# Ordering of dependent VectorE steps in the sparse-edge ranking: column totals, prefix hand-off and the predicated rank merge

A Trainium2 kernel in raw Bass, reviewed for correctness before it was run.

## The reference

~~~python
import numpy as np
import jax
import jax.numpy as jnp
def _softmax(x, axis=-1):
    return jax.nn.softmax(x, axis=axis)
def _gelu(x):
    return jax.nn.gelu(x, approximate=True)
def _silu(x):
    return jax.nn.silu(x)
def _sigmoid(x):
    return jax.nn.sigmoid(x)
def _layernorm(x, axis=-1, eps=1e-05):
    m = jnp.mean(x, axis=axis, keepdims=True)
    v = jnp.var(x, axis=axis, keepdims=True)
    return (x - m) / jnp.sqrt(v + eps)
def _scatter_add(tgt, idx, src, axis=0):
    return tgt.at[idx].add(src)
def _segment_sum(src, seg, n):
    return jax.ops.segment_sum(src, seg, n)
kernel_name = 'mk_gnn_preln_d1_gnn_r8_1a0c58'
def setup_inputs(seed: int=0):
    np.random.seed(seed)
    _w = jnp.asarray
    def _rec_inputs():
        import jax
        import jax.numpy as jnp
        _gk = jax.random.key(seed)
        x = -0.0003713 + 1 * jax.random.normal(jax.random.fold_in(_gk, 1), (12500, 128), jnp.float32)
        _s = jax.random.randint(jax.random.fold_in(_gk, 2), (100000,), 0, 12500, jnp.int32)
        _d = jax.random.randint(jax.random.fold_in(_gk, 3), (100000,), 0, 12500, jnp.int32)
        _loop = jnp.arange(12500, dtype=jnp.int32)
        src = jnp.concatenate([_s, _d, _loop])
        dst = jnp.concatenate([_d, _s, _loop])
        _o = jnp.argsort(dst, stable=True)
        src = src[_o]
        dst = dst[_o]
        return (x, src, dst)
    x, src, dst = _rec_inputs()
    def _L0_gnn_setup():
        import jax, jax.numpy as jnp
        import numpy as np
        N_NODES = 12500
        N_EDGES = 75000
        H = 128
        NUM_STEPS = 5
        key = jax.random.key(seed)
        ks = jax.random.split(key, 8)
        s = 0.05
        return {'x': jax.random.normal(ks[0], (N_NODES, H), dtype=jnp.float32), 'edge_index': jax.random.randint(ks[1], (2, N_EDGES), 0, N_NODES, dtype=jnp.int64), 'W_msg': jax.random.normal(ks[2], (H, H), dtype=jnp.float32) * s, 'b_msg': jax.random.normal(ks[3], (H,), dtype=jnp.float32) * s, 'W_ih': jax.random.normal(ks[4], (3 * H, H), dtype=jnp.float32) * s, 'W_hh': jax.random.normal(ks[5], (3 * H, H), dtype=jnp.float32) * s, 'b_ih': jax.random.normal(ks[6], (3 * H,), dtype=jnp.float32) * s, 'b_hh': jax.random.normal(ks[7], (3 * H,), dtype=jnp.float32) * s}
    _L0_gnn_all = _L0_gnn_setup()
    _L0_gnn_in = {k: v for k, v in _L0_gnn_all.items() if k in ('W_msg', 'b_msg', 'W_ih', 'W_hh', 'b_ih', 'b_hh')}
    del _L0_gnn_all
    return {'x': x, 'src': src, 'dst': dst, 'L0_gnn_W_msg': _L0_gnn_in['W_msg'], 'L0_gnn_b_msg': _L0_gnn_in['b_msg'], 'L0_gnn_W_ih': _L0_gnn_in['W_ih'], 'L0_gnn_W_hh': _L0_gnn_in['W_hh'], 'L0_gnn_b_ih': _L0_gnn_in['b_ih'], 'L0_gnn_b_hh': _L0_gnn_in['b_hh']}
def reference(x, src, dst, L0_gnn_W_msg, L0_gnn_b_msg, L0_gnn_W_ih, L0_gnn_W_hh, L0_gnn_b_ih, L0_gnn_b_hh):
    import jax
    import jax.numpy as jnp
    def _L0_gnn_ref(x, edge_index, W_msg, b_msg, W_ih, W_hh, b_ih, b_hh):
        import jax, jax.numpy as jnp
        import numpy as np
        N_NODES = 12500
        N_EDGES = 75000
        H = 128
        NUM_STEPS = 5
        num_nodes = x.shape[0]
        row, col = (edge_index[0], edge_index[1])
        def step(h, _):
            messages = h[col] @ W_msg.T + b_msg
            agg = jax.ops.segment_sum(messages, row, num_segments=num_nodes)
            gi = agg @ W_ih.T + b_ih
            gh = h @ W_hh.T + b_hh
            i_r, i_z, i_n = jnp.split(gi, 3, axis=-1)
            h_r, h_z, h_n = jnp.split(gh, 3, axis=-1)
            r = jax.nn.sigmoid(i_r + h_r)
            z = jax.nn.sigmoid(i_z + h_z)
            n = jnp.tanh(i_n + r * h_n)
            h_new = (1.0 - z) * n + z * h
            return (h_new, None)
        h, _ = jax.lax.scan(step, x, None, length=NUM_STEPS)
        return h
    edge_index = jnp.stack([src, dst])
    h = jnp.maximum(_layernorm(x, axis=-1), 0.0)
    x = x + _L0_gnn_ref(h, edge_index, L0_gnn_W_msg, L0_gnn_b_msg, L0_gnn_W_ih, L0_gnn_W_hh, L0_gnn_b_ih, L0_gnn_b_hh)
    return x
_drawn_inputs = setup_inputs
def setup_inputs(seed=0):
    import zlib
    import numpy as np
    out = dict(_drawn_inputs(seed))
    spreads = {}
    factors = {}
    for name, (base, spread) in spreads.items():
        noise = np.random.default_rng([zlib.crc32(name.encode()), seed]).standard_normal(out[name].shape)
        drawn = base * np.exp(spread * noise) if base else spread * noise
        out[name] = jnp.asarray(drawn.astype(out[name].dtype))
    for name, factor in factors.items():
        out[name] = (out[name] * factor).astype(out[name].dtype)
    return out
~~~

## The kernel before

This version failed with a data race:

~~~text
RaceCondition: Single-core race (core 0)
WRITE(f_work) without proper synchronization with prior op READ(f_work) which is DVE instruction #169, but this WRITE is only synchronized with DVE instructions through #168.
Prior Instruction I-23192 : DVE TensorScalarPtr wait:S[fast_dve_step]>=74 out=[dt.float32@f_picked_set:[[100, 128], [1, 100]]] in=[dt.float32@f_ident_set:[[128, 128], [1, 50], [64, 2]], dt.float32@f_work_set+1311:[[8704, 128], [1, 1]]] op0=AluOpType.mult reverse0=False op1=AluOpType.bypass reverse1=False apply_transpose=False is_tensor_scalar_addr=False is_scalar_tensor_tensor=False is_tensor_tensor_scan=False negate_second_output=False  update:S[fast_counts_ready]++1
Current Instruction I-23193 : DVE TensorTensor out=[dt.float32@f_work_set+656:[[8704, 128], [1, 656]]] in=[dt.float32@f_work_set+656:[[8704, 128], [1, 656]], dt.float32@f_work_set:[[8704, 128], [1, 656]]] op=AluOpType.subtract  update:S[fast_dve_step]++1
~~~

Parts that the change does not touch are left out, as marked.

~~~python
from contextlib import ExitStack
import concourse.bass as bass
from concourse import mybir
ALU = mybir.AluOpType
ACT = mybir.ActivationFunctionType
AX_X = mybir.AxisListType.X
F32 = mybir.dt.float32
F16 = mybir.dt.float16
BF16 = mybir.dt.bfloat16
F8 = mybir.dt.float8e4
F8W = mybir.dt.float8e5
I32 = mybir.dt.int32
U16 = mybir.dt.uint16
U8 = mybir.dt.uint8
P = 128
STEPS = 5
CHUNK = 512
GROUP = 4
ISETS = 4
PRIME = ISETS // 2
OHR = 4 * GROUP
SCALE = 2048.0
HOT = 16.0
ONE8 = 56
EPS = 1e-5
SC_HALF = 8
NO_NODE = 1023
PAST = 16383
HOT_LOW = 0x3C
HOT_UP = 0x6C
def build_fast(nc, ctx, flag_out, x, src, dst, W_msg, b_msg, W_ih, W_hh, b_ih, b_hh, out):
    N, H = x.shape
    E = src.shape[0]
    assert H == P
    NCH = -(-N // CHUNK)
    NPAD = NCH * CHUNK
    WIN = P
    HALF = CHUNK // 2
    NKEY = -(-N // HALF)
    NWIN = 4 * NCH
    assert WIN < N - (NCH - 1) * CHUNK < HALF and NKEY == 2 * NCH - 1
    K = E // (P - 3)
    ROWS = E // K
# ... lines 44 to 48 left out
    GJ = 5
    GK = T1 // GJ
    CODES = GJ * NCH
    assert GK * GJ == T1 and CODES <= P
    NO_CODE = 200.0
    WLEN = 1216
    UNITS = 6
    UT = T1 // UNITS
    assert UT == 2 * GJ
    PITCH = (CODES + GJ) * CHUNK
    K2 = 656
    T2 = N - N1
    NA, NB, NC = NCH - 1 - C1, 1, C1
    RANGES = {"A": [(0, 7), (6, 15), (13, 22), (20, 29)], "B": [(0, 7), (6, 12)], "C": [(0, 6), (5, 13), (11, 19), (17, 25)]}
    TILES = {cls: r[-1][1] + 1 for cls, r in RANGES.items()}
    TA, TB, TC = TILES["A"], TILES["B"], TILES["C"]
    FIELD = 4096
    assert max(TA, TC) * P < FIELD and FIELD * FIELD <= 2 ** 24
    COL_B = NA * TA
    COL_C = COL_B + TB
    T2C = COL_C + NC * TC
    T2P = T2C + K2
    SET = 4
    SETS = {cls: -(-n // SET) for cls, n in TILES.items()}
    RING = 8
    assert SETS == {"A": 8, "B": 4, "C": 7} and NA % 2 == 1 and NC % 2 == 1
    NT = -(-N // P)
    TD = NT - T1
    NFULL = (N - N1) // P
    NREM = N - N1 - NFULL * P
    BATCH = 8
    BODY = 6
    NBATCH = GK * P // BATCH
    PAIRS = BATCH // 2
    assert NBATCH % BODY == 0 and (PAIRS * BODY) % 3 == 0
    rec_dram = nc.dram_tensor("fast_rec", (P * T2P, 1), I32, kind="Internal").ap()
    hrows = nc.dram_tensor("fast_hrows", (2 * NPAD, 2 * H), F16, kind="Internal").ap()
    adj = nc.dram_tensor("fast_adj", (GK * P, PITCH), U8, kind="Internal").ap()
    deg_dram = nc.dram_tensor("fast_deg", (NCH, CHUNK), F32, kind="Internal").ap()
    steps_only = {}
    def sem(name):
        return ctx.enter_context(nc.semaphore("fast_" + name))
    def step_sem(name, shared=None):
        handle = ctx.enter_context(nc.semaphore(name))
        steps_only[shared or name] = handle
        return handle
    with ExitStack() as mem:
        def sb(name, shape, dt):
            return mem.enter_context(nc.sbuf_tensor("f_" + name, shape, dt))
        def psum(name, shape, dt):
            return mem.enter_context(nc.psum_tensor("f_" + name, shape, dt))
# ... lines 100 to 115 left out
        AW = T1 * CHUNK // 4
        a_u8 = ring[:, 0:AW].bitcast(U8)
        a_f8 = ring[:, 0:AW].bitcast(F8)
        G = ring[:, AW:AW + RING * SET * P].bitcast(F16)
        OH = ring[:, AW + RING * SET * P:AW + 2 * RING * SET * P].bitcast(F16)
# ... lines 121 to 124 left out
        RW = 3 * BATCH * CHUNK // 4
# ... lines 126 to 128 left out
        LW = RW + 3 * BATCH * P // 2
# ... lines 130 to 147 left out
        KEYS_HR = T1 * 2 * H * 2 // K2
# ... lines 149 to 217 left out
        base_col = sb("base_col", [P, 1], F32)
        by_window = ident[:].rearrange("p (u w) -> p w u", u=2)[:, 0:NWIN // 2, :]
        total = sb("total", [P, NWIN], F32)
        cum = sb("cum", [P, NWIN], F32)
        begin = sb("begin", [P, NWIN], F32)
        picked = sb("picked", [P, NWIN], F32)
        least = sb("least", [P, NWIN], F32)
        most = sb("most", [P, NWIN], F32)
# ... lines 226 to 258 left out
        groups_loaded = sem("groups_loaded")
        counts_ready = sem("counts_ready")
        prefix_ready = sem("prefix_ready")
        slots_ready = sem("slots_ready")
# ... lines 263 to 265 left out
        ranked = sem("ranked")
        rank_taken = sem("rank_taken")
        scattered = [sem(f"scattered_{a}") for a in range(4)]
        centred = sem("centred")
# ... lines 270 to 306 left out
        a_loaded = [step_sem(f"a_loaded_{i}", b) for i, b in enumerate(
            ("consts_ready", "dve_step", "counts_ready", "prefix_ready", "mask_step", "rank_step"))]
        dense_done = step_sem("dense_done", "sets_done")
        hr_loaded = [step_sem(f"hr_loaded_{i}", b) for i, b in enumerate(
# ... lines 311 to 343 left out
        X_PIECES = [[dense_piece(x, 0, T1)], other_pieces(x)]
        THIRD = T1 // 3
        X_FINAL = [other_pieces(x)] + [[dense_piece(x, a * THIRD, (a + 1) * THIRD)] for a in range(3)]
        OUT_FINAL = [other_pieces(out)] + [[dense_piece(out, a * THIRD, (a + 1) * THIRD)] for a in range(3)]
        FIN_QUADS = [-(-TD // 4), THIRD // 4, THIRD // 4, THIRD // 4]
        LN_HALF = [(0, T1), (T1, NT)]
        FIN_ORDER = list(range(T1 // 4, -(-NT // 4))) + list(range(T1 // 4))
        QUADS = [list(range(n, min(n + 4, NT))) for n in range(0, NT, 4)]
# ... lines 352 to 632 left out
        def _(pe):
# ... lines 634 to 663 left out
            mm.then_inc(columns_counted, 1)
            pe.wait_ge(counts_ready, 1)
            pe.matmul(ps_m[:, 0:NWIN], lhsT=ones_f[:], rhs=picked[:], start=True, stop=True).then_inc(prefix_ready, 1)
            pe.wait_ge(columns_ready, 1)
            pe.sem_inc(rank_taken, 3)
            for w in range(NKEY):
                pe.wait_ge(rank_taken, w + 1)
                for b in range(2):
                    pe.matmul(two_banks(pairs[w % 3])[:, b, :], lhsT=upto_h[:], rhs=two(hot_of(w))[:, b, :], start=True, stop=False)
# ... lines 673 to 722 left out
            with pe.If(fast > 0):
# ... lines 724 to 745 left out
                W = [slice(g * P, (g + 1) * P) for g in range(3)]
# ... lines 747 to 819 left out
        def _(dve):
# ... lines 821 to 843 left out
            nc.vector.tensor_scalar(last_f[:], ones_f[:], small[:, 0:1], None, ALU.mult)
            nc.vector.tensor_scalar(nodeq[:], iota_f[:, 0:GK + 1], float(GJ), small[:, 1:2], ALU.mult, ALU.add)
            nc.vector.tensor_scalar(firsts[:], sel_f, 0.0, None, ALU.is_ge)
            link(nc.vector.tensor_scalar(sel_f, sel_f, float(GJ), 1.0 / HOT, ALU.is_lt, ALU.mult))
            nc.vector.tensor_tensor(sel[:], sel_f, firsts[:], ALU.mult)
            nc.vector.tensor_scalar(upto_h[:], iota_f[:], part_f[:, 0:1], None, ALU.is_ge)
            nc.vector.scalar_tensor_tensor(out=pick_h[:], in0=ident[:, P // 2:P], scalar=float(FIELD), in1=ident[:, 0:P // 2],
                                           op0=ALU.mult, op1=ALU.add)
            link(nc.vector.memset(rows_h[:], 0.0))
            nc.vector.memset(rows_h[:, NKEY - 1:NKEY - 1 + P // 2 + 1:P // 2], 1.0)
            link(nc.vector.memset(least[:], -1.0))
            link(nc.vector.memset(most[:], float(E)))
            spans = {"C": (0, NC), "A": (NC, NA), "B": (NCH - 1, 1)}
            for cls, (first, chunks) in spans.items():
                for j, (_, b) in enumerate(RANGES[cls]):
                    at = slice(4 * first + j, 4 * (first + chunks - 1) + j + 1, 4)
                    nc.vector.memset(most[:, at], float((b + 1) * P))
                    if j + 1 < len(RANGES[cls]):
                        nc.vector.memset(least[:, at], float(RANGES[cls][j + 1][0] * P))
            dve.drain().then_inc(consts_ready, 1)
            dve.wait_ge(dst_loaded, 32)
            link(nc.vector.tensor_copy(small[:, 2:3], dfull[:, 0:1]))
            nc.vector.tensor_scalar(firsts[:], ident[:], small[:, 2:3], None, ALU.mult).then_inc(firsts_ready, 1)
            link(nc.vector.tensor_tensor(blk_f, dfull[:, 0:K], dfull[:, 1:K + 1], ALU.subtract))
            link(nc.vector.tensor_reduce(bad[:, 0:1], blk_f, AX_X, ALU.max))
            dve.wait_ge(pe_search, 1)
            link(nc.vector.tensor_scalar(junk[:, 0:P], ps_m[:, 0:P], nodeq[:, 0:1], 0.0, ALU.is_lt, ALU.add, accum_out=small[:, 3:4]))
            link(nc.vector.tensor_scalar(small[:, 3:4], small[:, 3:4], -1.0, 0.0, ALU.add, ALU.max))
            link(nc.vector.tensor_copy(smalli[:, 0:1], small[:, 3:4]))
            dve.sem_inc(dve_search, 1)
            def centre(half):
                first, last = LN_HALF[half]
                xs = xbuf[:, first:last, :]
                dve.wait_ge(x_loaded[half], 16 * len(X_PIECES[half]))
                link(nc.vector.tensor_reduce(lnm[:, 0, first:last], xs, AX_X, ALU.add))
                link(nc.vector.tensor_scalar(lnm[:, 0, first:last], lnm[:, 0, first:last], 1.0 / H, None, ALU.mult))
                nc.vector.tensor_tensor(xs, xs, lnm[:, 0, first:last].unsqueeze(2).to_broadcast([P, last - first, H]), ALU.subtract
                                        ).then_inc(centred, 1)
            def normalise(half):
                first, last = LN_HALF[half]
                xs = xbuf[:, first:last, :]
                dve.wait_ge(squared, half + 1)
                link(nc.vector.tensor_reduce(lnm[:, 1, first:last], hT[:, first * P:last * P].rearrange("p (t k) -> p t k", k=P), AX_X, ALU.add))
                nc.vector.tensor_scalar(lnm[:, 1, first:last], lnm[:, 1, first:last], 1.0 / H, EPS, ALU.mult, ALU.add).then_inc(var_ready, 1)
                dve.wait_ge(std_ready, half + 1)
                link(nc.vector.reciprocal(lnm[:, 2, first:last], lnm[:, 2, first:last]))
                nc.vector.scalar_tensor_tensor(out=xs, in0=xs, scalar=0.0, in1=lnm[:, 2, first:last].unsqueeze(2).to_broadcast([P, last - first, H]),
                                               op0=ALU.max, op1=ALU.mult).then_inc(ln_ready, 1)
            def low(half):
                first, last = LN_HALF[half]
                to = hr if half == 0 else lnrow
                dve.wait_ge(hi_ready, half + 1)
                nc.vector.scalar_tensor_tensor(out=to[:, :, H:2 * H], in0=xbuf[:, first:last, :], scalar=SCALE, in1=to[:, :, 0:H],
                                               op0=ALU.mult, op1=ALU.subtract).then_inc(lo_ready, 1)
            dve.wait_ge(blk_loaded, 16)
            link(nc.vector.tensor_scalar(junk, blk, nodeq[:, 0:1], 0.0, ALU.is_lt, ALU.add, accum_out=small[:, 4:5]))
            link(nc.vector.scalar_tensor_tensor(out=gs[:, 0:1], in0=small[:, 3:4], scalar=float(K), in1=small[:, 4:5], op0=ALU.mult, op1=ALU.add))
            link(nc.vector.tensor_scalar(small[:, 5:6], gs[:, 0:1], float(E - WLEN), None, ALU.min))
            link(nc.vector.tensor_copy(smalli[:, 1:2], small[:, 5:6]))
            dve.sem_inc(dve_search, 1)
            centre(0)
            dve.wait_ge(dwin_loaded, 16)
            for k in range(1, GK + 1):
                link(nc.vector.tensor_scalar(junk[:, 0:WLEN], dwin, nodeq[:, k:k + 1], 0.0, ALU.is_lt, ALU.add, accum_out=gc[:, k:k + 1]))
            link(nc.vector.tensor_scalar(gs[:, 1:GK + 1], gc[:, 1:GK + 1], small[:, 5:6], None, ALU.add))
            dve.drain().then_inc(firsts_ready, 1)
            nc.vector.tensor_scalar(bad[:, 2:3], gc[:, GK:GK + 1], -(WLEN - 0.5), None, ALU.add)
            link(nc.vector.tensor_tensor(gc[:, 0:GK], gs[:, 1:GK + 1], gs[:, 0:GK], ALU.subtract))
            link(nc.vector.tensor_reduce(bad[:, 1:2], gc[:, 0:GK], AX_X, ALU.max))
            link(nc.vector.tensor_scalar(bad[:, 1:2], bad[:, 1:2], -float(P), None, ALU.add))
            link(nc.vector.tensor_scalar(gc[:, 0:GK], gs[:, 0:GK], float(E - P), None, ALU.min))
            link(nc.vector.tensor_copy(gidx[:], gc[:, 0:GK]))
            dve.wait_ge(pe_search, 2)
            link(nc.vector.tensor_copy(small[:, 6:7], ps_m[:, 0:1]))
            nc.vector.tensor_scalar(bad[:, 3:4], small[:, 6:7], -1.0, float(E - P * K2), ALU.mult, ALU.add)
            link(nc.vector.scalar_tensor_tensor(out=small[:, 7:8], in0=part_f[:], scalar=float(K2), in1=small[:, 6:7], op0=ALU.mult, op1=ALU.add))
            link(nc.vector.tensor_scalar(small[:, 8:9], small[:, 7:8], float(E - K2), None, ALU.min))
            link(nc.vector.tensor_tensor(small[:, 9:10], small[:, 7:8], small[:, 8:9], ALU.subtract))
            link(nc.vector.tensor_copy(smalli[:, 2:3], small[:, 8:9]))
            dve.sem_inc(dve_search, 1)
            centre(1)
            def positions(node, f, q, a, i):
                link(nc.vector.tensor_copy(f, node))
                link(nc.vector.tensor_scalar(i, f, 1.0 / T1, 0.5 / T1 - 0.5, ALU.mult, ALU.add))
                link(nc.vector.tensor_copy(q, i))
                link(nc.vector.scalar_tensor_tensor(out=a, in0=q, scalar=-float(T1), in1=f, op0=ALU.mult, op1=ALU.add))
                over = i.bitcast(F32)
                link(nc.vector.tensor_scalar(over, a, float(T1), None, ALU.is_ge))
                link(nc.vector.scalar_tensor_tensor(out=a, in0=over, scalar=-float(T1), in1=a, op0=ALU.mult, op1=ALU.add))
                link(nc.vector.tensor_tensor(q, q, over, ALU.add))
                link(nc.vector.scalar_tensor_tensor(out=a, in0=a, scalar=float(P), in1=q, op0=ALU.mult, op1=ALU.add))
                beyond = i.bitcast(U16)[:, 0:f.shape[1]]
                link(nc.vector.tensor_scalar(beyond, f, float(N1), None, ALU.is_ge))
                link(nc.vector.copy_predicated(a, beyond, f))
                link(nc.vector.tensor_copy(i, a))
            jf = jj.bitcast(F32)
            b_f, b_q, b_a = (work[:, v * K2:(v + 1) * K2].bitcast(F32) for v in range(3))
            link(nc.vector.tensor_copy(jf, jj))
            link(nc.vector.tensor_scalar(jf, jf, small[:, 9:10], 99.0, ALU.is_lt, ALU.mult))
            link(nc.vector.tensor_scalar(past, jf, 0.0, None, ALU.is_gt))
            dve.wait_ge(list_loaded, 32)
            positions(d2s, b_f, b_q, b_a, d2s)
            tmp_i = b_q.bitcast(I32)
            link(nc.vector.tensor_scalar(tmp_i, d2s, HALF.bit_length() - 1, None, ALU.logical_shift_right))
            link(nc.vector.tensor_tensor(key_b, tmp_i, jf, ALU.add))
            link(nc.vector.tensor_scalar(tmp_i, d2s, WIN.bit_length() - 1, None, ALU.logical_shift_right))
            link(nc.vector.tensor_scalar(tmp_i, tmp_i, 1, None, ALU.bitwise_and))
            link(nc.vector.tensor_copy(upper, tmp_i))
            link(nc.vector.tensor_scalar(val_b, tmp_i, float(HOT_UP - HOT_LOW), float(HOT_LOW), ALU.mult, ALU.add))
            link(nc.vector.tensor_scalar(tmp_i, d2s, CHUNK - 1, None, ALU.bitwise_and))
            link(nc.vector.tensor_scalar(d2d, d2d, -float(N1), None, ALU.add))
            link(nc.vector.scalar_tensor_tensor(out=rec, in0=d2d, scalar=10, in1=tmp_i, op0=ALU.logical_shift_left, op1=ALU.bitwise_or))
            dve.drain()
            for w in range(NKEY):
                nc.vector.scalar_tensor_tensor(out=hot_of(w).bitcast(U8), in0=key_b, scalar=float(w), in1=val_b, op0=ALU.is_equal, op1=ALU.mult
                                               ).then_inc(hots_ready, 1)
            link(nc.vector.tensor_scalar(tmp_i, d2s, CHUNK.bit_length() - 1, None, ALU.logical_shift_right))
            link(nc.vector.tensor_scalar(mask, tmp_i, float(NC), None, ALU.is_ge))
            link(nc.vector.tensor_scalar(chunk_at, tmp_i, float(TC * P), float(COL_C * P - 1), ALU.mult, ALU.add))
            link(nc.vector.tensor_scalar(b_f, tmp_i, float(TA * P), -float(NC * TA * P + 1), ALU.mult, ALU.add))
            link(nc.vector.copy_predicated(chunk_at, mask, b_f))
            col_up = b_a.bitcast(I32)
            col_cnt, col_cum = b_f, b_q
            dve.wait_ge(columns_counted, 1)
            link(nc.vector.tensor_scalar(two(col_up), two_banks(ps_a), 1.0 / FIELD, 0.5 / FIELD - 0.5, ALU.mult, ALU.add))
            nc.vector.scalar_tensor_tensor(out=two(col_cnt[0:P // 2, :]), in0=two(col_up[0:P // 2, :]), scalar=-float(FIELD),
                                           in1=two_banks(ps_a)[0:P // 2], op0=ALU.mult, op1=ALU.add)
            nc.vector.tensor_copy(col_cnt[P // 2:P, :], col_up[P // 2:P, :])
            dve.drain()
            link(nc.vector.tensor_tensor_scan(col_cum, col_cnt, col_cnt, 0.0, ALU.add, ALU.max))
            nc.vector.tensor_scalar(picked[:].rearrange("p (w u) -> p w u", u=2), by_window, col_cum[:, K2 - 1:K2], None, ALU.mult
                                    ).then_inc(counts_ready, 1)
            link(nc.vector.tensor_tensor(col_cum, col_cum, col_cnt, ALU.subtract))
            def by_chunk(t):
                return t.rearrange("p (c j) -> p c j", j=4)
            dve.wait_ge(prefix_ready, 1)
            link(nc.vector.tensor_copy(total[:], ps_m[:, 0:NWIN]))
            link(nc.vector.tensor_tensor_scan(cum[:], total[:], total[:], 0.0, ALU.add, ALU.max))
            link(nc.vector.tensor_tensor(begin[:], cum[:], total[:], ALU.subtract))
            first_of = by_chunk(begin[:])[:, :, 0:1].to_broadcast([P, NCH, 4])
            link(nc.vector.tensor_tensor(by_chunk(cum[:]), by_chunk(cum[:]), first_of, ALU.subtract))
            link(nc.vector.tensor_tensor(begin[:], cum[:], total[:], ALU.subtract))
            link(nc.vector.tensor_tensor(picked[:].rearrange("p (w u) -> p w u", u=2), begin[:].rearrange("p (w u) -> p w u", u=2),
                                         by_window, ALU.mult))
            link(nc.vector.tensor_reduce(base_col[:], picked[:], AX_X, ALU.add))
            link(nc.vector.tensor_scalar(base_col[:], base_col[:], -float(FIELD // 2), None, ALU.add))
            nc.vector.tensor_scalar(col_pre, col_cum, base_col[:, 0:1], float(FIELD // 2 - 1 - P), ALU.add, ALU.min).then_inc(columns_ready, 1)
            link(nc.vector.tensor_tensor(most[:], cum[:], most[:], ALU.subtract))
            link(nc.vector.tensor_tensor(least[:], least[:], cum[:], ALU.subtract))
            link(nc.vector.tensor_tensor(most[:], most[:], least[:], ALU.max))
            nc.vector.tensor_reduce(bad[:, 4:5], most[:], AX_X, ALU.max)
            pos = b_a
            count_i = b_f.bitcast(I32)
            for w in range(NKEY):
                dve.wait_ge(ranked, w + 1)
                nc.vector.copy_predicated(two(pos), two(hot_of(w).bitcast(U8)), two_banks(pairs[w % 3])).then_inc(rank_taken, 1)
            dve.drain()
            for part in (slice(0, K2 // 2), slice(K2 // 2, K2)):
                link(nc.vector.tensor_scalar(tmp_i[:, part], pos[:, part], float((FIELD // 2) * (FIELD + 1)), None, ALU.add))
                link(nc.vector.tensor_scalar(count_i[:, part], tmp_i[:, part], FIELD - 1, None, ALU.bitwise_and))
                link(nc.vector.tensor_copy(pos[:, part], count_i[:, part]))
                link(nc.vector.tensor_scalar(count_i[:, part], tmp_i[:, part], FIELD.bit_length() - 1, FIELD - 1,
                                             ALU.logical_shift_right, ALU.bitwise_and))
                link(nc.vector.tensor_copy(b_q[:, part], count_i[:, part]))
                link(nc.vector.copy_predicated(pos[:, part], upper[:, part], b_q[:, part]))
                link(nc.vector.scalar_tensor_tensor(out=pos[:, part], in0=pos[:, part], scalar=1.0, in1=chunk_at[:, part],
                                                    op0=ALU.max, op1=ALU.add))
                link(nc.vector.tensor_copy(b_f[:, part], pos_i[:, part]))
                link(nc.vector.copy_predicated(pos[:, part], past[:, part], b_f[:, part]))
                link(nc.vector.tensor_copy(pos_i[:, part], pos[:, part]))
                link(nc.vector.tensor_scalar(tmp_i[:, part], pos_i[:, part], 7, None, ALU.logical_shift_right))
                link(nc.vector.tensor_scalar(pos_i[:, part], pos_i[:, part], P - 1, None, ALU.bitwise_and))
                link(nc.vector.scalar_tensor_tensor(out=pos[:, part], in0=pos_i[:, part], scalar=float(T2P), in1=tmp_i[:, part],
                                                    op0=ALU.mult, op1=ALU.add))
                link(nc.vector.tensor_copy(pos_i[:, part], pos[:, part]))
                dve.sem_inc(slots_ready, 1)
            normalise(0)
            normalise(1)
            low(0)
            low(1)
            g_f, g_q, g_a = (work[:, v * GK * P:(v + 1) * GK * P].bitcast(F32) for v in range(3))
            dve.wait_ge(groups_loaded, 16 * 2 * GK)
            positions(sg, g_f, g_q, g_a, sg)
            link(nc.vector.tensor_scalar(g_q.bitcast(I32), sg, CHUNK - 1, None, ALU.bitwise_and))
            link(nc.vector.tensor_copy(g_a, g_q.bitcast(I32)))
            dve.drain().then_inc(codes_ready, 1)
            link(nc.vector.tensor_scalar(sg, sg, CHUNK.bit_length() - 1, None, ALU.logical_shift_right))
            link(nc.vector.tensor_tensor(g_f.rearrange("p (k e) -> p k e", e=P), dg.rearrange("p (k e) -> p k e", e=P),
                                         nodeq[:, 0:GK].unsqueeze(2).to_broadcast([P, GK, P]), ALU.subtract))
            link(nc.vector.tensor_scalar(g_f, g_f, -1.0, float(GJ), ALU.max, ALU.min))
            link(nc.vector.scalar_tensor_tensor(out=g_q, in0=sg, scalar=float(GJ), in1=g_f, op0=ALU.mult, op1=ALU.add))
            g_t = dg.bitcast(F32)
            link(nc.vector.tensor_scalar(g_t, g_f, 0.0, NO_CODE, ALU.is_lt, ALU.mult))
            link(nc.vector.tensor_tensor(g_q, g_q, g_t, ALU.add))
            link(nc.vector.tensor_scalar(g_t, g_f, float(GJ), NO_CODE, ALU.is_ge, ALU.mult))
            link(nc.vector.tensor_tensor(g_q, g_q, g_t, ALU.add))
            dve.drain().then_inc(codes_ready, 1)
            dve.wait_ge(w_copied, 2)
            nc.vector.tensor_tensor(bsum[:], bih_sb[:], bhh_sb[:], ALU.add)
            dve.wait_ge(codes_copied, 2 * (GK // 4))
            link(nc.vector.tensor_copy(pairT_i, locT))
            link(nc.vector.tensor_scalar(byteT.bitcast(I32), pairT_i, 1, None, ALU.bitwise_and))
            link(nc.vector.tensor_scalar(byteT, byteT.bitcast(I32), float(ONE8 * 255), float(ONE8), ALU.mult, ALU.add))
            link(nc.vector.tensor_scalar(pairT_i, pairT_i, 1, None, ALU.logical_shift_right))
            link(nc.vector.tensor_copy(pairT, pairT_i))
            dve.wait_ge(ln_stored, 16)
            link(nc.vector.tensor_copy(ps_m[:, 0:CHUNK // 2], iota_h[:].bitcast(F32)))
            with dve.Fori(0, NBATCH // BODY) as i:
                for b in range(BODY):
                    slot = b % 3
                    col = i * (BODY * BATCH) + b * BATCH
                    dve.wait_ge(pair_built, i * (BODY * PAIRS) + b * PAIRS + 1)
                    nc.vector.tensor_tensor(
                        hot_l[:, slot * BATCH * P:(slot + 1) * BATCH * P].rearrange("p (g c) -> p g c", c=P),
                        iota_p[:, 0:P].unsqueeze(1).to_broadcast([P, BATCH, P]),
                        codeT[:, bass.ds(col, BATCH)].unsqueeze(2).to_broadcast([P, BATCH, P]), ALU.is_equal)
                    for v in range(BATCH):
                        m = slot * BATCH + v
                        ins = nc.vector.tensor_scalar(hot_rw[:, m * HALF:(m + 1) * HALF], iota_p[:, 0:HALF], pairT[:, bass.ds(col + v, 1)],
                                                      byteT[:, bass.ds(col + v, 1)], ALU.is_equal, ALU.mult)
                        if v % 2 == 1:
                            ins.then_inc(hot_ready, 1)
            dve.wait_ge(deg_summed, 1)
            link(nc.vector.tensor_copy(deg1, ps_deg[:]))
            nc.vector.tensor_reduce(bad[:, 7:8], ps_deg[:], AX_X, ALU.add)
            link(nc.vector.tensor_reduce(bad[:, 5:6], ps_deg[:], AX_X, ALU.max))
            link(nc.vector.tensor_scalar(bad[:, 5:6], bad[:, 5:6], -2048.0, None, ALU.add))
            dve.drain().then_inc(deg1_ready, 1)
            dve.sem_inc(bad_ready, 1)
            dve.wait_ge(bad_summed, 1)
            link(nc.vector.tensor_tensor(small[:, 10:11], ps_m[:, 0:1], small[:, 6:7], ALU.subtract))
            link(nc.vector.tensor_tensor(bad[:, 6:7], small[:, 10:11], small[:, 10:11], ALU.mult))
            link(nc.vector.memset(bad[:, 7:8], 0.0))
            link(nc.vector.tensor_scalar(bad[:], bad[:], 0.0, None, ALU.max))
            dve.drain().then_inc(bad_ready, 1)
            dve.wait_ge(bad_summed, 2)
            link(nc.vector.tensor_reduce(small[:, 11:12], ps_m[:, 0:8], AX_X, ALU.add))
            nc.vector.tensor_scalar(flag_sb[0:1, :], small[0:1, 11:12], 0.0, None, ALU.is_le).then_inc(flag_ready, 1)
            dve.wait_ge(rec_loaded, 16)
            dve.wait_ge(deg_stored, 16)
            link(nc.vector.tensor_scalar(idx_tab[:, 0:T2C], rec_sb, 10, None, ALU.logical_shift_right))
            link(nc.vector.tensor_scalar(idx_tab[:, 0:T2C], idx_tab[:, 0:T2C], float(N1), None, ALU.add))
            link(nc.vector.tensor_scalar(rec_sb, rec_sb, NO_NODE, None, ALU.bitwise_and))
            link(nc.vector.tensor_copy(loc, rec_sb))
            for cls, at, chunks in (("A", 0, NA), ("B", COL_B, NB), ("C", COL_C, NC)):
                tiles = loc[:, at:at + chunks * TILES[cls]].rearrange("p (c t) -> p c t", t=TILES[cls])
                for j in range(1, len(RANGES[cls])):
                    part = tiles[:, :, RANGES[cls][j - 1][1] + 1:RANGES[cls][j][1] + 1]
                    nc.vector.tensor_scalar(part, part, -float(j * WIN), None, ALU.add)
            link(nc.vector.tensor_scalar(idx_tab[:, T2C:2 * T2C], idx_tab[:, 0:T2C], float(NPAD), None, ALU.add))
            dve.drain().then_inc(tables_ready, 1)
            fast = dve.value_load(flag_sb[0:1, 0:1], min_val=0, max_val=1)
            with dve.If(fast > 0):
                dve.sem_inc(h_ready, 1)
                def update(n, c):
                    h_c = hT[:, bass.ds(c * CHUNK, CHUNK)]
                    dve.wait_ge(gates_done, n + 1)
                    dve.wait_ge(deg_loaded, n * 16)
                    dve.sem_inc(dve_turns, 1)
                    nc.vector.scalar_tensor_tensor(out=r_sb, in0=deg[:], scalar=bias_c[:, 0:1], in1=ps_r,
                                                   op0=ALU.mult, op1=ALU.add).then_inc(pre_ready, 1)
                    nc.vector.scalar_tensor_tensor(out=z_sb, in0=deg[:], scalar=bias_c[:, 1:2], in1=ps_z,
                                                   op0=ALU.mult, op1=ALU.add).then_inc(pre_ready, 1)
                    nc.vector.scalar_tensor_tensor(out=n_sb, in0=deg[:], scalar=bias_c[:, 2:3], in1=ps_in,
                                                   op0=ALU.mult, op1=ALU.add).then_inc(in_done, 1)
                    dve.wait_ge(rz_ready, n)
                    nc.vector.scalar_tensor_tensor(out=t_sb, in0=ps_hn, scalar=bhh_sb[:, 2:3], in1=r_sb,
                                                   op0=ALU.add, op1=ALU.mult).then_inc(t_done, 1)
                    dve.wait_ge(in_done, n)
                    dve.wait_ge(t_done, n)
                    nc.vector.tensor_tensor(t_sb, n_sb, t_sb, ALU.add).then_inc(t2_ready, 1)
                    dve.wait_ge(n_ready, n)
                    nc.vector.tensor_tensor(t_sb, h_c, n_sb, ALU.subtract).then_inc(upd_step, 1)
                    dve.wait_ge(upd_step, n * 4 - 3)
                    nc.vector.tensor_tensor(t_sb, t_sb, z_sb, ALU.mult).then_inc(upd_step, 1)
                    dve.wait_ge(upd_step, n * 4 - 2)
                    nc.vector.tensor_tensor(h_c, n_sb, t_sb, ALU.add).then_inc(upd_step, 1)
                    dve.wait_ge(upd_step, n * 4 - 1)
                    dve.wait_ge(rows_turned, n)
                    nc.vector.tensor_scalar(hi, h_c, SCALE, None, ALU.mult).then_inc(upd_step, 1)
                    dve.wait_ge(upd_step, n * 4)
                    nc.vector.scalar_tensor_tensor(out=lo, in0=h_c, scalar=SCALE, in1=hi,
                                                   op0=ALU.mult, op1=ALU.subtract).then_inc(h_ready, 1)
                def add_parts(q, s, buf):
                    dve.wait_ge(s_hi, q + 1)
                    dve.wait_ge(s_turned, q)
                    dve.sem_inc(dve_turns, 1)
# ... lines 1131 to 1191 left out
def build_general(nc, ctx, steps_only, verdict, x, src, dst, W_msg, b_msg, W_ih, W_hh, b_ih, b_hh, out):
    N, H = x.shape
    E = src.shape[0]
    assert H == P
    NCH = -(-N // CHUNK)
    NPAD = NCH * CHUNK
    NT = -(-N // P)
    K = -(-E // (P * 2 * SC_HALF)) * 2 * SC_HALF
    FULL = E // K
    REM = E - FULL * K
    assert FULL == P - 1
    GE = GROUP * P
    GMAX = -(-((P * K) // GE + NCH) // ISETS) * ISETS
    T = GMAX * GROUP
    LNT = 14
    assert NT % LNT == 0
    NLN = NT // LNT
    NFULL = N // P
    NREM = N - NFULL * P
    rec_dram = nc.dram_tensor("rec_dram", (P * T, 1), I32, kind="Internal").ap()
    hrows = nc.dram_tensor("hrows", (2 * NPAD, 2 * H), F16, kind="Internal").ap()
    with ExitStack() as mem:
        def sb(name, shape, dt):
            return mem.enter_context(nc.sbuf_tensor(name, shape, dt))
        def psum(name, shape, dt):
            return mem.enter_context(nc.psum_tensor(name, shape, dt))
        def sem(name):
            return steps_only[name] if name in steps_only else ctx.enter_context(nc.semaphore(name))
# ... lines 1220 to 1282 left out
        G = sb("G", [P, 2 * GROUP * 2 * H], F16)
        OH = mid[:, 0:OHR * CHUNK // 2].bitcast(F16)
        srz = lnrow[:].rearrange("p t a k -> p (t a k)").bitcast(F32)
        S = srz[:, 0:CHUNK]
# ... lines 1287 to 1302 left out
        dve_step = sem("dve_step")
        counts_ready = sem("counts_ready")
        prefix_ready = sem("prefix_ready")
        mask_step = sem("mask_step")
# ... lines 1307 to 1358 left out
        PIECES = [len(x_tiles(x, g, xg[:, 0])) for g in range(NLN)]
# ... lines 1360 to 1471 left out
        def _(act):
            act.wait_ge(verdict_loaded, 16)
            fast = act.value_load(verdict_sb[0:1, 0:1], min_val=0, max_val=1)
            with act.If(fast < 1):
# ... lines 1476 to 1482 left out
                TURNS = K // (2 * SC_HALF)
# ... lines 1484 to 1532 left out
        def _(pe):
            pe.wait_ge(verdict_loaded, 16)
            fast = pe.value_load(verdict_sb[0:1, 0:1], min_val=0, max_val=1)
            with pe.If(fast < 1):
                pe.sem_inc(sets_done, 5)
                pe.sem_inc(rows_turned, 1)
                pe.wait_ge(counts_ready, 1)
                pe.matmul(ps_r[:, 0:NCH], lhsT=ones_f[:], rhs=cnt[:], start=True, stop=True)
                pe.matmul(ps_z[:, 0:NCH], lhsT=before[:], rhs=cnt[:], start=True, stop=True).then_inc(prefix_ready, 1)
# ... lines 1542 to 1624 left out
        def _(dve):
            dve.wait_ge(verdict_loaded, 16)
            fast = dve.value_load(verdict_sb[0:1, 0:1], min_val=0, max_val=1)
            with dve.If(fast < 1):
# ... lines 1629 to 1655 left out
                with dve.Fori(0, NCH) as b:
# ... lines 1657 to 1659 left out
                    dve.wait_ge(rank_step, b + 1)
                dve.drain().then_inc(counts_ready, 1)
                dve.wait_ge(prefix_ready, 1)
                link(nc.vector.tensor_scalar(grp_f[:], ps_r[:, 0:NCH], float(GE - 1), float(GE), ALU.add, ALU.max))
# ... lines 1664 to 1730 left out
                link(nc.vector.tensor_scalar(idx_tab[:, T:2 * T], idx_tab[:, 0:T], float(NPAD), None, ALU.add))
                dve.drain().then_inc(tables_ready, 1)
                total = dve.value_load(chunk_end[0:1, NCH:NCH + 1], min_val=1, max_val=GMAX)
                def hots(n0, c):
# ... lines 1735 to 1780 left out
def build_gnn(nc, *args):
    verdict = nc.dram_tensor("verdict", (1, 1), I32, kind="Internal").ap()
# ... lines 1783 to 1785 left out
_INS = ["x", "src", "dst", "L0_gnn_W_msg", "L0_gnn_b_msg", "L0_gnn_W_ih", "L0_gnn_W_hh", "L0_gnn_b_ih", "L0_gnn_b_hh"]
def kernel(**inputs):
# ... lines 1788 to 1793 left out
    for name in _INS:
        a = _np.ascontiguousarray(inputs[name])
        arrays[f"in_{name}_dram"] = a
        args.append(nc.dram_tensor(f"in_{name}_dram", a.shape, _mybir.dt.from_np(a.dtype), kind="ExternalInput").ap())
    shape = inputs["x"].shape
    args.append(nc.dram_tensor("out_0_dram", shape, _mybir.dt.float32, kind="ExternalOutput").ap())
# ... lines 1800 to 1803 left out
~~~

## The change

The fast path sorts the edges of the sparse nodes into window slots. VectorE scans per-column counts and hands diagonal totals to TensorE for a prefix. It then merges 49 rank products from three rotating PSUM pairs into one position buffer. This revision completes the read of the last scan column before the scan buffer is rewritten, and signals `counts_ready` from a separate increment. It also makes each predicated merge wait for its own completion before the next one starts, replacing a single drain after the loop.

~~~diff
--- before.py
+++ after.py
@@ -970,10 +970,10 @@
                                            in1=two_banks(ps_a)[0:P // 2], op0=ALU.mult, op1=ALU.add)
             nc.vector.tensor_copy(col_cnt[P // 2:P, :], col_up[P // 2:P, :])
             dve.drain()
             link(nc.vector.tensor_tensor_scan(col_cum, col_cnt, col_cnt, 0.0, ALU.add, ALU.max))
-            nc.vector.tensor_scalar(picked[:].rearrange("p (w u) -> p w u", u=2), by_window, col_cum[:, K2 - 1:K2], None, ALU.mult
-                                    ).then_inc(counts_ready, 1)
+            link(nc.vector.tensor_scalar(picked[:].rearrange("p (w u) -> p w u", u=2), by_window, col_cum[:, K2 - 1:K2], None, ALU.mult))
+            dve.sem_inc(counts_ready, 1)
             link(nc.vector.tensor_tensor(col_cum, col_cum, col_cnt, ALU.subtract))
             def by_chunk(t):
                 return t.rearrange("p (c j) -> p c j", j=4)
             dve.wait_ge(prefix_ready, 1)
@@ -996,9 +996,9 @@
             count_i = b_f.bitcast(I32)
             for w in range(NKEY):
                 dve.wait_ge(ranked, w + 1)
                 nc.vector.copy_predicated(two(pos), two(hot_of(w).bitcast(U8)), two_banks(pairs[w % 3])).then_inc(rank_taken, 1)
-            dve.drain()
+                dve.wait_ge(rank_taken, w + 4)
             for part in (slice(0, K2 // 2), slice(K2 // 2, K2)):
                 link(nc.vector.tensor_scalar(tmp_i[:, part], pos[:, part], float((FIELD // 2) * (FIELD + 1)), None, ALU.add))
                 link(nc.vector.tensor_scalar(count_i[:, part], tmp_i[:, part], FIELD - 1, None, ALU.bitwise_and))
                 link(nc.vector.tensor_copy(pos[:, part], count_i[:, part]))
~~~

## The check

The check is the build for the chip, then a run in the instruction-level simulator with its race detector on. The run must end, and the outputs must be finite and agree with the reference within bounds. The ways it can end:

A. it passes
B. a data race: two accesses to the same memory (SBUF, PSUM or DRAM) that nothing orders, a PSUM bank conflict among them
C. a semaphore race: a wait that different increments can meet, or an increment or clear that is not ordered with a wait and can change what the wait sees
D. deadlock or hang: instructions wait on each other for ever, whether the build finds the cycle, the simulator stops, or the run times out
E. NaN or inf turns up in an output or on the way
F. wrong values: finite, but they differ from the reference by more than the check allows
G. a read of memory that was never written or still holds another tile's data, or an access out of bounds
H. the build refuses the kernel: no space, an operand or instruction that the hardware rules do not allow, or a check of the builder such as low-precision accumulation
I. the chip stops the program with an error

## The review, before the run

**Reported race.**
- The old `tensor_scalar` read `col_cum[:, K2 - 1:K2]`, which is `f_work` element 1311, and incremented only `counts_ready`. The next subtract writes elements 656..1311 with no wait.
- The read now goes through `link`. The trace shows a linked step leaving a `fast_dve_step` wait on the instruction that follows (`>=74` on the old read), so the new wait is `>=75`.
- That wait falls before `dve.sem_inc(counts_ready, 1)` and so before the subtract in program order. The write-after-read is closed.

**`counts_ready` hand-off.**
- TensorE waits for 1, and VectorE now gives 1 from its sequencer after `picked` is complete. A bare sequencer increment would not prove completion, but the wait before it does.
- `dve.sem_inc(dve_search, 1)` after a linked copy has the same form and ran before the old failure.
- `picked` is rewritten only after `prefix_ready`, so the matmul has finished reading it.
- `ps_m` was last read by a linked copy into `small[:, 6:7]`.

**Rank loop counts.**
- TensorE adds 3 to `rank_taken` after `columns_ready`. VectorE adds 1 per trip.
- After trip w the total is 3 + (w + 1) = w + 4, exactly the new wait. With NKEY = 49 the last wait is 52 and the final value is 52.
- TensorE's +3 precedes every `ranked` increment, so no other set of increments can meet the VectorE wait. It cannot hang either, because the copy's own completion supplies the last count.
- TensorE at trip w waits for w + 1, so copies 0..w-3 are complete. That frees `pairs[w % 3]`. For w = 0..2 the wait is met by the +3, and earlier `ps_a` and `ps_m` reads precede `columns_ready`.

**Successive merges.**
- Each `copy_predicated` writes the same `two(pos)`. The old loop had no wait on VectorE's own previous merge; the new one does.
- Losing the drain is harmless. The last wait covers all earlier VectorE instructions in order, including the unlinked `col_pre` step that reads `col_cum` and the unlinked reduce into `bad[:, 4:5]`.
- The Trainium skill's VectorE page says the automatic pipeline flush does not make a same-engine read-after-write safe. A semaphore wait is therefore the right instrument.

**Aliases in `work`.**
- `b_f` = `col_cnt` = `count_i`; `b_q` = `col_cum` = `tmp_i`; `b_a` = `col_up` = `pos`. Readers of the old contents are linked, drained or covered by a later link.
- `pos` is fully written as `col_up` before the first merge, so elements with no key read tiny finite values. `past` replaces them later.

**Slot decoding.** Every step in both halves is linked before `slots_ready`, and the halves use disjoint columns.

**Numerics.**
- 0x3C and 0x6C as float8e5 are 1 and 4096 = FIELD.
- `col_pre` is capped at 1919. Adding 2048 and a partition count of at most 128 gives 4095, which fits one field.
- Packed values stay within 2^24, exact in fp32.
- Expected loads per chunk are about 3159, 3671 and 1520 edges, against room for 3328, 3840 and 1664.

**Later VectorE code.** `normalise`, `low`, `positions`, the batch loop, the flag sums and `update` show no unordered read followed by an overlapping write. The extra link shifts later `dve_step` values; this is safe if `link` keeps its own count, as its uses suggest.

**Least trusted place.** Everything downstream of the old stop was not reached by the previous run. The tail of TensorE's rank loop, the GpSimd scatters reading `pos_i` and `rec`, and the placement of those buffers relative to `g_f`, `g_q` and `g_a` in `work` are not shown. A second race there is the main danger.

Chances: A 0.63, B 0.17, C 0.04, D 0.04, E 0.01, F 0.05, G 0.03, H 0.02, I 0.01.

Forecast: A.

## The result

The version passed the check. It also gave the right result on a Trainium2 chip.

## Why

**What the earlier run decides.** The earlier version failed on one printed race. The old read of `col_cum[:, K2 - 1:K2]` takes `f_work` element 1311, which is the last column of `b_q` (656 + 655). The next subtract writes elements 656 to 1311. The read raised only `fast_counts_ready`, and the write was synchronized with VectorE "only ... through #168", while the read was #169.

**The column-total read.** The new line wraps the read in `link(...)`. The printed trace shows how a link behaves at this point: the instruction after the linked scan carried `wait:S[fast_dve_step]>=74`. A link on the read therefore puts a completion wait ahead of `link(nc.vector.tensor_tensor(col_cum, col_cum, col_cnt, ALU.subtract))`. The write-after-read now has an order that the detector accepts.

**The signal to TensorE.** `dve.sem_inc(counts_ready, 1)` now stands alone. The Trainium skill's PSUM page warns that an increment on a sequencer-only instruction can fire while earlier engine work is in flight. The link's wait before it is what makes `picked` complete when TensorE passes `pe.wait_ge(counts_ready, 1)`. The same bare increment after an unlinked `tensor_scalar` could have let the matmul read `picked` early.

**The rank loop.** TensorE runs `pe.sem_inc(rank_taken, 3)` before its loop, and each merge adds 1.
- Before the merge of trip w completes, the count is w + 3. Once it completes, the count is w + 4.
- `dve.wait_ge(rank_taken, w + 4)` is therefore met by that merge and nothing earlier. With NKEY = 49 the last wait is 52, which is also the final total.
- A wait of w + 3 can be met without that merge, so it would not order it before the next one. With the drain gone, the first read of `pos` after the loop would then be unordered against the last merge.
- A wait of w + 5 would need the next merge, which stands later in the same VectorE stream. VectorE would wait for ever.
- The two sources of `rank_taken` cannot be confused. A merge follows `dve.wait_ge(ranked, w + 1)`, and the rank products behind `ranked` follow the +3 in TensorE's code.

**Merge on merge.** In the old loop no wait ordered merge w behind merges w-1 and w-2. TensorE's `pe.wait_ge(rank_taken, w + 1)` implies only merges up to w-3. All of them write `two(pos)`. The new wait closes this.

**Removing the drain.** After the loop, `tmp_i` overwrites the storage of `col_cum`, which the unlinked `col_pre` step reads. That step raises `columns_ready`. TensorE waits for it before the loop, and VectorE then waits on `ranked`. The read is thus complete by a cross-engine chain as well as by the last wait.

**Numbers.** `col_pre` is at most 1919. Adding 2048 and at most 128 gives 4095, so each field holds, and two packed fields stay below 2^24.

**What is not settled.** The two edits came together. Whether the first alone would have passed, or whether the old rank loop would have been reported, was not run. The body of `link`, the tail of TensorE's rank loop and the GpSimd scatters are in lines left out; for them the pass speaks, and for `link` also the wait printed in the trace.

## On a chip

A pass in the simulator with the race detector covers the orderings and values of that model, and leaves open whether real pipeline timing gives the same data; here the version also gave the right result on a Trainium2 chip. That matters for same-engine hand-offs, since the Trainium skill's VectorE page measured stale data between consecutive VectorE instructions with no semaphore. No chip run of the earlier version is printed, so whether its race would have corrupted anything there is not shown.

## The review in hindsight

The forecast of A was right. The deciding step was the count "After trip w the total is 3 + (w + 1) = w + 4, exactly the new wait", together with the check that TensorE's +3 comes before any merge. That excluded both an idle wait and a hang. The second sound step was to read the link's effect from the printed `fast_dve_step` wait, instead of assuming that program order would protect the subtract.

The review also saw that a bare `dve.sem_inc` proves nothing by itself and named the wait that makes it safe. It placed its remaining doubt on code after the old stop, which was fair: the old run printed no finding past the subtract.

One small weakness remains. The review covers the lost drain with "The last wait covers all earlier VectorE instructions in order", which leans on in-order completion. For `col_pre` there was a firmer argument in the code: `columns_ready`, then TensorE's loop, then `dve.wait_ge(ranked, w + 1)`.

## What to carry to other kernels

When an instruction signals another engine, check separately what orders it against the next instruction on its own engine that rewrites its input; the outgoing semaphore does not do that unless its own engine waits on it, directly or through a chain back. When a completion signal moves from the instruction to a bare increment, look for a completion wait between the two. For a semaphore with a head start whose awaited increment adds 1, write the count just before and just after that increment: the wait should equal the second number, since one less can be met without that increment and one more hangs if the next increment stands behind the wait.
